# A change to a kernel

A Trainium2 kernel in raw Bass. Each change is traced through the code before it is run; then its result is given, and at the end why.

## The inputs

The reference program's inputs, by name, type and shape:

~~~text
dense_ctx: float32 [512, 16]
ids: int32 [512, 26]
tbl_0: float32 [12500, 32]
tbl_1: float32 [12500, 32]
tbl_2: float32 [1000, 32]
tbl_3: float32 [125000, 32]
tbl_4: float32 [12500, 32]
tbl_5: float32 [125000, 32]
tbl_6: float32 [1000, 32]
tbl_7: float32 [1000, 32]
tbl_8: float32 [12500, 32]
tbl_9: float32 [1000, 32]
tbl_10: float32 [1250, 32]
tbl_11: float32 [12500, 32]
tbl_12: float32 [125000, 32]
tbl_13: float32 [125000, 32]
tbl_14: float32 [1250, 32]
tbl_15: float32 [125000, 32]
tbl_16: float32 [1000, 32]
tbl_17: float32 [12500, 32]
tbl_18: float32 [1250, 32]
tbl_19: float32 [125000, 32]
tbl_20: float32 [12500, 32]
tbl_21: float32 [1250, 32]
tbl_22: float32 [125000, 32]
tbl_23: float32 [1250, 32]
tbl_24: float32 [1250, 32]
tbl_25: float32 [1250, 32]
W_top1: float32 [272, 512]
b_top1: float32 [512]
W_top2: float32 [512, 256]
b_top2: float32 [256]
W_top3: float32 [256, 1]
L0_rec_W1: float32 [128, 26, 26]
L0_rec_b1: float32 [128]
L0_rec_W2: float32 [128, 128, 26]
L0_rec_b2: float32 [128]
~~~

## The kernel

This version passes the check below.

~~~python
from contextlib import ExitStack
import concourse.bass as bass
from concourse import mybir
F32 = mybir.dt.float32
I32 = mybir.dt.int32
ALU = mybir.AluOpType
ACT = mybir.ActivationFunctionType
P = 128
EMB = 32
FIELDS = 26
HALF = FIELDS // 2
SHIFTS = HALF // 2 + 1
WRAP = SHIFTS - 1
HPAIR = HALF * SHIFTS
PAIRS = 2 * HPAIR + 1
C1 = PAIRS - P
ONE = FIELDS
JW = FIELDS + 1
H = 128
BATCH = 512
TILES = BATCH // P
QUADS = 4
GROUPS = P // QUADS
GSTEP = 4
STEPS = GROUPS // GSTEP
NSTEP = GSTEP * QUADS
COL_A = P + 96
COL_B = COL_A + HALF + WRAP
PCOLS = COL_B + HALF + WRAP
M1 = 96 + HALF
PARTS = [(0, 13, COL_A), (13, 20, COL_B), (20, 26, COL_B + 7)]
D_CTX = 16
N_TOP1 = 512
N_TOP2 = 256
MT1 = N_TOP1 // P
MT2 = N_TOP2 // P
def dlrm_tower(nc, dense_ctx, ids, tables, W_top1, b_top1, W_top2, b_top2, W_top3, W1, b1, W2, b2, out):
    with ExitStack() as ctx:
        def sb(name, shape, dt=F32):
            return ctx.enter_context(nc.sbuf_tensor(name, shape, dt))
        def sem(name):
            return ctx.enter_context(nc.semaphore(name))
        w1 = sb("w1", [P, FIELDS, FIELDS])
        w2 = sb("w2", [P, H, FIELDS])
        wt1 = sb("wt1", [P, 2, N_TOP1])
        wt1c = sb("wt1c", [D_CTX, N_TOP1])
        wt2 = sb("wt2", [P, MT1, N_TOP2])
        vec = sb("vec", [10, P])
        dctx = sb("dctx", [P, TILES, D_CTX])
        ident = sb("ident", [P, P])
        ones = sb("ones", [P, P])
        vecT = sb("vecT", [P, 10])
        b2x32 = sb("b2x32", [P, 1])
        dctxT = sb("dctxT", [D_CTX, BATCH])
        w2t = sb("w2t", [P, FIELDS, H])
        w1ab = sb("w1ab", [P, HALF, HALF])
        w1s = sb("w1s", [P, PAIRS])
        ct = [sb(f"ct{s}", [P, HALF, HALF, HALF]) for s in range(2)]
        cross = sb("cross", [P, FIELDS, PAIRS])
        v0 = sb("v0", [P, FIELDS, H])
        v1 = sb("v1", [P, HALF, H])
        w1sT0 = sb("w1sT0", [P, H])
        w1sT1 = sb("w1sT1", [64, H])
        wabT = sb("wabT", [P, HALF, H])
        idx = [sb(f"idx{i}", [P, FIELDS], I32) for i in range(2)]
        rows = sb("rows", [P, FIELDS, EMB])
        prod = sb("prod", [P, GROUPS, PCOLS])
        diag = sb("diag", [P, GROUPS, JW, QUADS])
        t0 = sb("t0", [P, JW, P])
        t1 = sb("t1", [P, HALF + 1, P])
        gram = sb("gram", [P, HALF, P])
        z = [sb(f"z{i}", [P, P]) for i in range(2)]
        zc = sb("zc", [D_CTX, P])
        h1 = sb("h1", [P, MT1, P])
        h2 = sb("h2", [P, MT2, P])
        y = sb("y", [1, BATCH])
        bank = [ctx.enter_context(nc.psum_tensor(f"bank{i}", [P, 512], F32)) for i in range(8)]
        MOM = [(bank[0], bank[1]), (bank[2], bank[3])]
        Z1, Z2, L1, L2 = bank[4], bank[5], bank[6], bank[7]
        SETUP_BANKS = 6
        s_w1, s_w2, s_vec, s_ctx, s_wt = (sem(n) for n in ("s_w1", "s_w2", "s_vec", "s_ctx", "s_wt"))
        s_idx = [sem(f"s_idx{i}") for i in range(2)]
        s_got = [sem(f"s_got{i}") for i in range(3)]
        s_ident = sem("s_ident")
        s_pad = sem("s_pad")
        s_dv = sem("s_dv")
        s_w1s = sem("s_w1s")
        s_cross = sem("s_cross")
        s_su = sem("s_su")
        s_sf = sem("s_sf")
        s_turn = [sem(f"s_turn{i}") for i in range(3)]
        s_dup = sem("s_dup")
        s_diag = sem("s_diag")
        s_pa = sem("s_pa")
        s_pb = sem("s_pb")
        s_mom = sem("s_mom")
        s_e1 = sem("s_e1")
        s_e0 = sem("s_e0")
        s_eg = sem("s_eg")
        s_z = sem("s_z")
        s_zs = sem("s_zs")
        s_zc = sem("s_zc")
        s_l1 = sem("s_l1")
        s_h1 = sem("s_h1")
        s_l2 = sem("s_l2")
        s_h2 = sem("s_h2")
        s_l3 = sem("s_l3")
        s_y = sem("s_y")
        s_out = sem("s_out")
        s_go = sem("s_go")
        setup = [("vec", 0, 1), ("ctx", 0, TILES)]
        setup += [("w2t", j, min(4, FIELDS - j)) for j in range(0, FIELDS, 4)]
        setup += [("ctA", x, min(3, HALF - x)) for x in range(0, HALF, 3)]
        setup += [("ctB", x, min(3, HALF - x)) for x in range(0, HALF, 3)]
        setup += [("wabT", x, min(4, HALF - x)) for x in range(0, HALF, 4)]
        setup += [("w1sT", 0, 2)]
        setup += [("v0", j, min(4, FIELDS - j)) for j in range(0, FIELDS, 4)]
        setup += [("v1", j, min(4, FIELDS - j)) for j in range(0, FIELDS, 4)]
        where = {}
        for q, (kind, first, n) in enumerate(setup):
            where[kind, first] = q + 1
        done = {kind: where[kind, first] for kind, first, n in setup}
        block = ctx.enter_context(nc.Block())
        @block.sync
        def _(sp):
            ids_v = ids.rearrange("(t p) f -> t p f", p=P)
            for i in range(2):
                sp.dma_start(idx[i][:], ids_v[i]).then_inc(s_idx[i], 16)
            sp.dma_start(w2[:], W2).then_inc(s_w2, 16)
            sp.dma_start(w1[:], W1).then_inc(s_w1, 16)
            sp.dma_start(wt1[:], W_top1[0:2 * H, :].rearrange("(c p) n -> p c n", p=P)).then_inc(s_wt, 16)
            sp.dma_start(wt1c[:], W_top1[2 * H:2 * H + D_CTX, :]).then_inc(s_wt, 16)
            sp.dma_start(wt2[:], W_top2.rearrange("(c p) n -> p c n", p=P)).then_inc(s_wt, 16)
            for i in range(2):
                for part, (f0, f1, _) in enumerate(PARTS):
                    sp.wait_ge(s_got[part], 16 * (f1 - f0) * (i + 1))
                sp.dma_start(idx[i][:], ids_v[2 + i]).then_inc(s_idx[i], 16)
            sp.wait_ge(s_y, TILES)
            sp.dma_start(out.rearrange("(o b) c -> o (b c)", o=1), y[:]).then_inc(s_out, 16)
            sp.wait_ge(s_out, 16)
        @block.gpsimd
        def _(pool):
            nc.gpsimd.memset(ones[:], 1.0).then_inc(s_ident, 1)
            pool.wait_ge(s_ident, 1)
            nc.gpsimd.affine_select(out=ident[:], in_=ones[:], compare_op=ALU.is_equal, fill=0.0, base=0,
                                    pattern=[[-1, P]], channel_multiplier=1).then_inc(s_ident, 1)
            with nc.gpsimd.Fori(0, TILES // 2) as u:
                for i in range(2):
                    pool.wait_ge(s_idx[i], u * 16 + 16)
                    for part, (f0, f1, _) in enumerate(PARTS):
                        pool.wait_ge(s_turn[part], u * 2 + i + 1)
                        pool.sem_inc(s_go, 1)
                        for f in range(f0, f1):
                            pool.indirect_dma_start(
                                rows[:, f, :], None, tables[f],
                                bass.IndirectOffsetOnAxis(ap=idx[i][:, f:f + 1], axis=0)).then_inc(s_got[part], 16)
        @block.tensor
        def _(pe):
            pe.sem_inc(s_mom, STEPS)
            pe.sem_inc(s_z, 1)
            pe.sem_inc(s_l1, 1)
            pe.wait_ge(s_ident, 2)
            for q, (kind, x0, n) in enumerate(setup):
                ps = bank[q % SETUP_BANKS]
                if q >= SETUP_BANKS:
                    pe.wait_ge(s_sf, q - SETUP_BANKS + 1)
                if kind == "vec":
                    pe.wait_ge(s_vec, 80)
                    mm = nc.tensor.transpose(ps[:, 0:10], vec[:], ident[0:10, 0:10])
                elif kind == "ctx":
                    pe.wait_ge(s_ctx, 16)
                    for i in range(n):
                        mm = nc.tensor.transpose(ps[0:D_CTX, i * P:(i + 1) * P], dctx[:, i, :], ident[:])
                elif kind == "w2t":
                    if x0 == 0:
                        pe.wait_ge(s_w2, 16)
                    for i in range(n):
                        mm = nc.tensor.transpose(ps[:, i * H:(i + 1) * H], w2[:, :, x0 + i], ident[:])
                elif kind in ("ctA", "ctB"):
                    if x0 == 0:
                        pe.wait_ge(s_w1s, 1)
                        pe.wait_ge(s_sf, done["w2t"])
                    lo = 0 if kind == "ctA" else HALF
                    rhs = w1ab[:] if kind == "ctA" else w1ab[:].rearrange("h b a -> h a b")
                    for i in range(n):
                        mm = nc.tensor.matmul(ps[:, i * HALF * HALF:(i + 1) * HALF * HALF], w2t[:, lo + x0 + i, :], rhs,
                                              start=True, stop=True)
                elif kind == "wabT":
                    for i in range(n):
                        mm = nc.tensor.transpose(ps[0:HALF, i * H:(i + 1) * H], w1ab[:, x0 + i, :], ident[:])
                elif kind == "w1sT":
                    pe.wait_ge(s_w1s, 2)
                    nc.tensor.transpose(ps[:, 0:H], w1s[:, 0:P], ident[:])
                    mm = nc.tensor.transpose(ps[0:C1, H:2 * H], w1s[:, P:PAIRS], ident[:])
                elif kind == "v0":
                    if x0 == 0:
                        pe.wait_ge(s_cross, 1)
                    for i in range(n):
                        cols = slice(i * H, (i + 1) * H)
                        nc.tensor.matmul(ps[:, cols], w1s[:, 0:P], w2t[:, x0 + i, :], start=True, stop=False)
                        mm = nc.tensor.matmul(ps[:, cols], cross[:, x0 + i, 0:P], ident[:], start=False, stop=True)
                elif kind == "v1":
                    for i in range(n):
                        cols = slice(i * H, (i + 1) * H)
                        adds = x0 + i < HALF
                        mm = nc.tensor.matmul(ps[0:C1, cols], w1s[:, P:PAIRS], w2t[:, x0 + i, :], start=True, stop=not adds)
                        if adds:
                            mm = nc.tensor.matmul(ps[0:C1, cols], cross[:, x0 + i, P:PAIRS], ident[:],
                                                  start=False, stop=True)
                mm.then_inc(s_su, 1)
            pe.wait_ge(s_sf, len(setup))
            pe.wait_ge(s_pad, 1)
            pe.wait_ge(s_wt, 48)
            with nc.tensor.Fori(0, TILES) as t:
                pe.wait_ge(s_diag, t * 12 + 12)
                pe.wait_ge(s_pa, t + 1)
                for s in range(STEPS):
                    m0, m1 = MOM[s % 2]
                    pe.wait_ge(s_pb, t * STEPS + s + 1)
                    if s >= 2:
                        pe.wait_ge(s_e0, t * STEPS + s - 1)
                        pe.wait_ge(s_eg, t * STEPS + s - 1)
                    for g in range(GSTEP):
                        G = s * GSTEP + g
                        mov = diag[:, G, :, :].rearrange("p j r -> p (j r)")
                        nc.tensor.matmul(m0[:, g * P:g * P + JW * QUADS], prod[:, G, 0:P], mov, start=True, stop=True)
                        mm = nc.tensor.matmul(m1[0:M1, g * P:g * P + JW * QUADS], prod[:, G, P:P + M1], mov,
                                              start=True, stop=True)
                    mm.then_inc(s_mom, 1)
                pe.wait_ge(s_e0, t * STEPS + STEPS)
                for j in range(FIELDS):
                    nc.tensor.matmul(Z2[:, 0:P], v0[:, j, :], t0[:, j, :], start=j == 0, stop=False)
                nc.tensor.matmul(Z1[:, 0:P], w1sT0[:], t0[:, ONE, :], start=True, stop=False)
                for s in range(HALF):
                    nc.tensor.matmul(Z2[:, 0:P], v1[0:64 + C1, s, :], t1[0:64 + C1, s, :], start=False,
                                     stop=s == HALF - 1)
                nc.tensor.matmul(Z1[:, 0:P], w1sT1[0:C1, :], t1[0:C1, HALF, :], start=False, stop=False)
                pe.wait_ge(s_eg, t * STEPS + STEPS)
                for b in range(HALF):
                    mm = nc.tensor.matmul(Z1[:, 0:P], wabT[96:96 + HALF, b, :], gram[96:96 + HALF, b, :],
                                          start=False, stop=b == HALF - 1)
                mm.then_inc(s_z, 1)
                pe.wait_ge(s_zs, t * 2 + 2)
                pe.wait_ge(s_zc, t + 1)
                for m in range(MT1):
                    cols = slice(m * P, (m + 1) * P)
                    nc.tensor.matmul(L1[:, cols], wt1c[:, cols], zc[:], start=True, stop=False)
                    nc.tensor.matmul(L1[:, cols], wt1[:, 0, cols], z[0][:], start=False, stop=False)
                    mm = nc.tensor.matmul(L1[:, cols], wt1[:, 1, cols], z[1][:], start=False, stop=True)
                mm.then_inc(s_l1, 1)
                pe.wait_ge(s_h1, t * MT1 + MT1)
                for m in range(MT2):
                    cols = slice(m * P, (m + 1) * P)
                    for c in range(MT1):
                        mm = nc.tensor.matmul(L2[:, cols], wt2[:, c, cols], h1[:, c, :], start=c == 0, stop=c == MT1 - 1)
                mm.then_inc(s_l2, 1)
                pe.wait_ge(s_h2, t * MT2 + MT2)
                for c in range(MT2):
                    mm = nc.tensor.matmul(L1[0:1, 0:P], vecT[:, 8 + c:9 + c], h2[:, c, :], start=c == 0, stop=c == MT2 - 1)
                mm.then_inc(s_l3, 1)
        @block.scalar
        def _(act):
            act.dma_start(vec[0:1, :], b1.rearrange("(o n) -> o n", o=1)).then_inc(s_vec, 16)
            act.dma_start(vec[1:2, :], b2.rearrange("(o n) -> o n", o=1)).then_inc(s_vec, 16)
            act.dma_start(vec[2:6, :], b_top1.rearrange("(o n) -> o n", n=P)).then_inc(s_vec, 16)
            act.dma_start(vec[6:8, :], b_top2.rearrange("(o n) -> o n", n=P)).then_inc(s_vec, 16)
            act.dma_start(vec[8:10, :], W_top3.rearrange("(o n) c -> o (n c)", n=P)).then_inc(s_vec, 16)
            act.dma_start(dctx[:], dense_ctx.rearrange("(t p) c -> p t c", p=P)).then_inc(s_ctx, 16)
            for q, (kind, x0, n) in enumerate(setup):
                ps = bank[q % SETUP_BANKS]
                act.wait_ge(s_su, q + 1)
                if kind == "vec":
                    ins = nc.scalar.copy(vecT[:], ps[:, 0:10])
                elif kind == "ctx":
                    ins = nc.scalar.copy(dctxT[:], ps[0:D_CTX, 0:BATCH])
                elif kind == "w2t":
                    ins = nc.scalar.copy(w2t[:, x0:x0 + n, :], ps[:, 0:n * H].rearrange("p (j h) -> p j h", h=H))
                elif kind in ("ctA", "ctB"):
                    ins = nc.scalar.copy(ct[kind == "ctB"][:, x0:x0 + n, :, :].rearrange("p x b a -> p (x b a)"),
                                         ps[:, 0:n * HALF * HALF])
                elif kind == "wabT":
                    ins = nc.scalar.copy(wabT[96:96 + HALF, x0:x0 + n, :],
                                         ps[0:HALF, 0:n * H].rearrange("p (j h) -> p j h", h=H))
                elif kind == "w1sT":
                    nc.scalar.copy(w1sT0[:], ps[:, 0:H])
                    ins = nc.scalar.copy(w1sT1[0:C1, :], ps[0:C1, H:2 * H])
                elif kind == "v0":
                    ins = nc.scalar.copy(v0[:, x0:x0 + n, :], ps[:, 0:n * H].rearrange("p (j h) -> p j h", h=H))
                elif kind == "v1":
                    if x0 == 0:
                        act.wait_ge(s_pad, 1)
                    both = ps[0:C1, 0:n * H].rearrange("p (s o h) -> p s o h", o=2, h=H)
                    half = slice(x0 // 2, x0 // 2 + n // 2)
                    nc.scalar.copy(v1[0:C1, half, :], both[:, :, 0, :])
                    ins = nc.scalar.copy(v1[64:64 + C1, half, :], both[:, :, 1, :])
                ins.then_inc(s_sf, 1)
            with nc.scalar.Fori(0, TILES) as t:
                act.wait_ge(s_mom, t * STEPS + STEPS)
                act.wait_ge(s_pad, 1)
                for part, (f0, f1, col) in enumerate(PARTS):
                    act.wait_ge(s_turn[part], t + 2)
                    for r in range(QUADS):
                        q = slice(32 * r, 32 * r + 32)
                        nc.scalar.copy(diag[q, :, f0:f1, r], prod[q, :, col:col + f1 - f0]).then_inc(s_diag, 1)
                for s in range(STEPS):
                    m0, m1 = MOM[s % 2]
                    n = slice(s * NSTEP, (s + 1) * NSTEP)
                    act.wait_ge(s_mom, t * STEPS + STEPS + s + 1)
                    if s == 0:
                        act.wait_ge(s_z, t + 1)
                    def view(m, p, j0, j1, step):
                        return m[0:p, :].rearrange("p (g j r) -> p j g r", g=GSTEP, r=QUADS)[:, j0:j1:step]
                    def dst(x, p0, p, js):
                        return x[p0:p0 + p, js, n].rearrange("p j (g r) -> p j g r", r=QUADS)
                    nc.scalar.copy(dst(t1, 0, C1, slice(0, HALF + 1)), view(m1, C1, 0, JW, 2))
                    nc.scalar.copy(dst(t1, 64, C1, slice(0, HALF)), view(m1, C1, 1, JW, 2)).then_inc(s_e1, 1)
                    nc.scalar.copy(dst(t0, 0, P, slice(0, JW)), view(m0, P, 0, JW, 1)).then_inc(s_e0, 1)
                act.wait_ge(s_l1, t + 2)
                for m in range(MT1):
                    nc.scalar.activation(h1[:, m, :], L1[:, m * P:(m + 1) * P], ACT.Relu,
                                         bias=vecT[:, 2 + m:3 + m]).then_inc(s_h1, 1)
                act.wait_ge(s_l2, t + 1)
                for m in range(MT2):
                    nc.scalar.activation(h2[:, m, :], L2[:, m * P:(m + 1) * P], ACT.Relu,
                                         bias=vecT[:, 6 + m:7 + m]).then_inc(s_h2, 1)
        @block.vector
        def _(dve):
            chain = [0]
            def link(ins):
                chain[0] += 1
                ins.then_inc(s_dv, 1)
            def linked():
                dve.wait_ge(s_dv, chain[0])
            for part in range(3):
                dve.sem_inc(s_turn[part], 1)
            link(nc.vector.memset(prod[:, :, PAIRS:COL_A], 0.0))
            link(nc.vector.memset(prod[:, :, PAIRS - 1], 1.0))
            link(nc.vector.memset(diag[:], 0.0))
            link(nc.vector.memset(t1[32:64, :, :], 0.0))
            link(nc.vector.memset(v1[32:64, :, :], 0.0))
            linked()
            for r in range(QUADS):
                ins = nc.vector.memset(diag[32 * r:32 * r + 32, :, ONE, r], 1.0)
            ins.then_inc(s_pad, 1)
            dve.wait_ge(s_w1, 16)
            nc.vector.tensor_tensor(w1ab[:], w1[:, 0:HALF, HALF:FIELDS].rearrange("h a b -> h b a"),
                                    w1[:, HALF:FIELDS, 0:HALF], ALU.add).then_inc(s_w1s, 1)
            w1f = w1[:].rearrange("h i l -> h (i l)")
            step = FIELDS + 1
            def diagonal(i, l, n):
                a = i * FIELDS + l
                return w1f[:, a:a + (n - 1) * step + 1:step]
            for side in range(2):
                o = side * HALF
                for d in range(SHIFTS):
                    c = side * HPAIR + d * HALF
                    if d == 0:
                        nc.vector.tensor_copy(w1s[:, c:c + HALF], diagonal(o, o, HALF))
                        continue
                    k = HALF - d
                    nc.vector.tensor_tensor(w1s[:, c:c + k], diagonal(o, o + d, k), diagonal(o + d, o, k), ALU.add)
                    nc.vector.tensor_tensor(w1s[:, c + k:c + HALF], diagonal(o + k, o, d), diagonal(o, o + k, d), ALU.add)
            dve.wait_ge(s_sf, where["vec", 0])
            nc.vector.tensor_scalar(b2x32[:], vecT[:, 1:2], float(EMB), None, ALU.mult)
            nc.vector.tensor_copy(w1s[:, PAIRS - 1:PAIRS], vecT[:, 0:1]).then_inc(s_w1s, 1)
            link(nc.vector.memset(cross[:, 0:HALF, 0:HPAIR], 0.0))
            link(nc.vector.memset(cross[:, HALF:FIELDS, HPAIR:P], 0.0))
            link(nc.vector.memset(cross[:, 0:HALF, PAIRS - 1], 0.0))
            for side in range(2):
                dve.wait_ge(s_sf, done["ctB" if side else "ctA"])
                js = slice(HALF, FIELDS) if side == 0 else slice(0, HALF)
                for d in range(SHIFTS):
                    for i0, n, up in ((0, HALF - d, d), (HALF - d, d, d - HALF)):
                        if n == 0:
                            continue
                        c = side * HPAIR + d * HALF + i0
                        dest = cross[:, js, c:c + n]
                        one = skew(ct[side], i0 + up, i0, n)
                        if d == 0:
                            nc.vector.tensor_copy(dest, one)
                        else:
                            ins = nc.vector.tensor_tensor(dest, one, skew(ct[side], i0, i0 + up, n), ALU.add)
            ins.then_inc(s_cross, 1)
            with nc.vector.Fori(0, TILES) as t:
                dve.wait_ge(s_mom, t * STEPS + STEPS)
                for part, (f0, f1, col) in enumerate(PARTS):
                    dve.wait_ge(s_got[part], (t + 1) * (16 * (f1 - f0)))
                    nc.vector.transpose(prod[:, :, col:col + f1 - f0].rearrange("p g f -> p f g"),
                                        rows[:, f0:f1, :]).then_inc(s_turn[part], 1)
                    if part == 0:
                        dve.wait_ge(s_turn[0], t + 2)
                        nc.vector.tensor_copy(prod[:, :, COL_A + HALF:COL_A + HALF + WRAP],
                                              prod[:, :, COL_A:COL_A + WRAP]).then_inc(s_dup, 1)
                        dve.wait_ge(s_dup, t * 2 + 1)
                        products(nc.vector, prod, 0, GROUPS, COL_A, 0).then_inc(s_pa, 1)
                    if part == 1:
                        dve.wait_ge(s_turn[1], t + 2)
                        nc.vector.tensor_copy(prod[:, :, COL_B + HALF:COL_B + HALF + WRAP],
                                              prod[:, :, COL_B:COL_B + WRAP]).then_inc(s_dup, 1)
                dve.wait_ge(s_turn[2], t + 2)
                dve.wait_ge(s_dup, t * 2 + 2)
                for s in range(STEPS + 2):
                    if s < STEPS:
                        products(nc.vector, prod, s * GSTEP, GSTEP, COL_B, HPAIR).then_inc(s_pb, 1)
                    if s >= 2:
                        m1 = MOM[s % 2][1]
                        dve.wait_ge(s_mom, t * STEPS + STEPS + s - 1)
                        dve.wait_ge(s_e1, t * STEPS + s - 1)
                        if s == 2:
                            dve.wait_ge(s_z, t + 1)
                        n = slice((s - 2) * NSTEP, (s - 1) * NSTEP)
                        nc.vector.tensor_copy(
                            gram[96:96 + HALF, :, n].rearrange("p j (g r) -> p j g r", r=QUADS),
                            m1[96:96 + HALF, :].rearrange("p (g j r) -> p j g r", g=GSTEP, r=QUADS)[:, HALF:FIELDS]
                        ).then_inc(s_eg, 1)
                dve.wait_ge(s_l1, t + 1)
                nc.vector.tensor_copy(zc[:].rearrange("p (g r) -> p r g", r=QUADS),
                                      dctxT[:, bass.ds(t * P, P)].rearrange("p (r g) -> p r g", r=QUADS)).then_inc(s_zc, 1)
                dve.wait_ge(s_z, t + 2)
                nc.vector.tensor_copy(z[0][:], Z1[:, 0:P]).then_inc(s_zs, 1)
                nc.vector.tensor_scalar(z[1][:], Z2[:, 0:P], b2x32[:, 0:1], None, ALU.add).then_inc(s_zs, 1)
                dve.wait_ge(s_l3, t + 1)
                nc.vector.tensor_copy(y[0:1, bass.ds(t * P, P)].rearrange("p (r g) -> p r g", r=QUADS),
                                      L1[0:1, 0:P].rearrange("p (g r) -> p r g", r=QUADS)).then_inc(s_y, 1)
def skew(ct, x, a, n):
    return with_dims(ct[:, x, :, a:a + 1], [HALF, HALF], [HALF * HALF + 1, n])
def with_dims(ap, *dims):
    return bass.AP(tensor=ap.tensor, offset=ap.offset, ap=[list(ap.ap[0])] + [list(d) for d in dims])
def products(eng, prod, g0, groups, col, pair0):
    dst = prod[:, g0:g0 + groups, pair0:pair0 + HPAIR].rearrange("p g (d i) -> p g d i", i=HALF)
    start = prod[:, g0:g0 + groups, col:col + HALF]
    left = with_dims(start, [PCOLS, groups], [0, SHIFTS], [1, HALF])
    right = with_dims(start, [PCOLS, groups], [1, SHIFTS], [1, HALF])
    return eng.tensor_tensor(dst, left, right, ALU.mult)
NAMES = (["dense_ctx", "ids"] + [f"tbl_{i}" for i in range(FIELDS)]
         + ["W_top1", "b_top1", "W_top2", "b_top2", "W_top3", "L0_rec_W1", "L0_rec_b1", "L0_rec_W2", "L0_rec_b2"])
def kernel(**inputs):
    import numpy as _np
    import concourse.bacc as _bacc
    from concourse import mybir as _mybir
    from concourse.bass_utils import run_bass_kernel_spmd as _run
    nc = _bacc.Bacc("TRN2", target_bir_lowering=False, num_devices=1)
    arrays, aps = {}, {}
    for name in NAMES:
        a = _np.ascontiguousarray(inputs[name])
        arrays[f"in_{name}_dram"] = a
        aps[name] = nc.dram_tensor(f"in_{name}_dram", a.shape, _mybir.dt.from_np(a.dtype), kind="ExternalInput").ap()
    out = nc.dram_tensor("out_0_dram", (BATCH, 1), _mybir.dt.float32, kind="ExternalOutput").ap()
    dlrm_tower(nc, aps["dense_ctx"], aps["ids"], [aps[f"tbl_{i}"] for i in range(FIELDS)],
               aps["W_top1"], aps["b_top1"], aps["W_top2"], aps["b_top2"], aps["W_top3"],
               aps["L0_rec_W1"], aps["L0_rec_b1"], aps["L0_rec_W2"], aps["L0_rec_b2"], out)
    r = _run(nc, [arrays], core_ids=[0])
    return r.results[0]["out_0_dram"]
~~~

## The check

Each version is built for the chip and then run in the instruction-level simulator with its race detector on. The run must end, and the outputs must be finite and agree with the reference within bounds. A version can fail by a data race, a semaphore race, a deadlock, NaN or inf, wrong values, a read of memory that it has not written, or a refusal by the build. The simulator fills memory that was never written with NaN and refuses most reads of bytes that still belong to an earlier tile. The race detector takes semaphore waits and drains, with what follows from them, as order. Queue order serves between TensorE's matmuls and transposes, except in the row-tile case below; on another engine it does not order a compute instruction's write after an earlier compute instruction's read, whatever the distance. It also counts as data races, when nothing orders them, two engines on one PSUM bank and 32-partition quadrant, reads included; two matmuls from different row tiles of one tiling mode into one bank and quadrant; and two Pool instructions in which different Q7 cores both read or both write the same 16 partitions, the cores being counted from each operand's start partition. A wait on an engine's compute instruction covers its earlier compute instructions. Most reads of SBUF or PSUM bytes last written under another tensor's name are refused, padding included.

## Change 1, to the kernel above

~~~diff
--- before.py
+++ after.py
@@ -24,7 +24,9 @@
 GSTEP = 4
 STEPS = GROUPS // GSTEP
 NSTEP = GSTEP * QUADS
+COL_A2 = P + 64
 COL_A = P + 96
+GB = HALF - HALF // 2
 COL_B = COL_A + HALF + WRAP
 PCOLS = COL_B + HALF + WRAP
 M1 = 96 + HALF
@@ -61,16 +63,15 @@
         v1 = sb("v1", [P, HALF, H])
         w1sT0 = sb("w1sT0", [P, H])
         w1sT1 = sb("w1sT1", [64, H])
-        wabT = sb("wabT", [P, HALF, H])
+        wabT = sb("wabT", [P, GB, H])
         idx = [sb(f"idx{i}", [P, FIELDS], I32) for i in range(2)]
         rows = sb("rows", [P, FIELDS, EMB])
         prod = sb("prod", [P, GROUPS, PCOLS])
         diag = sb("diag", [P, GROUPS, JW, QUADS])
         t0 = sb("t0", [P, JW, P])
         t1 = sb("t1", [P, HALF + 1, P])
-        gram = sb("gram", [P, HALF, P])
+        gram = sb("gram", [P, GB, P])
         z = [sb(f"z{i}", [P, P]) for i in range(2)]
-        zc = sb("zc", [D_CTX, P])
         h1 = sb("h1", [P, MT1, P])
         h2 = sb("h2", [P, MT2, P])
         y = sb("y", [1, BATCH])
@@ -99,7 +100,6 @@
         s_eg = sem("s_eg")
         s_z = sem("s_z")
         s_zs = sem("s_zs")
-        s_zc = sem("s_zc")
         s_l1 = sem("s_l1")
         s_h1 = sem("s_h1")
         s_l2 = sem("s_l2")
@@ -108,10 +108,10 @@
         s_y = sem("s_y")
         s_out = sem("s_out")
         s_go = sem("s_go")
-        setup = [("vec", 0, 1), ("ctx", 0, TILES)]
-        setup += [("w2t", j, min(4, FIELDS - j)) for j in range(0, FIELDS, 4)]
+        setup = [("w2t", j, min(4, FIELDS - j)) for j in range(0, FIELDS, 4)]
         setup += [("ctA", x, min(3, HALF - x)) for x in range(0, HALF, 3)]
         setup += [("ctB", x, min(3, HALF - x)) for x in range(0, HALF, 3)]
+        setup += [("vec", 0, 1), ("ctx", 0, TILES)]
         setup += [("wabT", x, min(4, HALF - x)) for x in range(0, HALF, 4)]
         setup += [("w1sT", 0, 2)]
         setup += [("v0", j, min(4, FIELDS - j)) for j in range(0, FIELDS, 4)]
@@ -126,7 +126,7 @@
             ids_v = ids.rearrange("(t p) f -> t p f", p=P)
             for i in range(2):
                 sp.dma_start(idx[i][:], ids_v[i]).then_inc(s_idx[i], 16)
-            sp.dma_start(w2[:], W2).then_inc(s_w2, 16)
+            sp.dma_start(w2[:, 0:H // 2, :], W2[:, 0:H // 2, :]).then_inc(s_w2, 16)
             sp.dma_start(w1[:], W1).then_inc(s_w1, 16)
             sp.dma_start(wt1[:], W_top1[0:2 * H, :].rearrange("(c p) n -> p c n", p=P)).then_inc(s_wt, 16)
             sp.dma_start(wt1c[:], W_top1[2 * H:2 * H + D_CTX, :]).then_inc(s_wt, 16)
@@ -158,7 +158,6 @@
         def _(pe):
             pe.sem_inc(s_mom, STEPS)
             pe.sem_inc(s_z, 1)
-            pe.sem_inc(s_l1, 1)
             pe.wait_ge(s_ident, 2)
             for q, (kind, x0, n) in enumerate(setup):
                 ps = bank[q % SETUP_BANKS]
@@ -173,7 +172,7 @@
                         mm = nc.tensor.transpose(ps[0:D_CTX, i * P:(i + 1) * P], dctx[:, i, :], ident[:])
                 elif kind == "w2t":
                     if x0 == 0:
-                        pe.wait_ge(s_w2, 16)
+                        pe.wait_ge(s_w2, 32)
                     for i in range(n):
                         mm = nc.tensor.transpose(ps[:, i * H:(i + 1) * H], w2[:, :, x0 + i], ident[:])
                 elif kind in ("ctA", "ctB"):
@@ -211,7 +210,7 @@
             pe.wait_ge(s_sf, len(setup))
             pe.wait_ge(s_pad, 1)
             pe.wait_ge(s_wt, 48)
-            with nc.tensor.Fori(0, TILES) as t:
+            def moments(t):
                 pe.wait_ge(s_diag, t * 12 + 12)
                 pe.wait_ge(s_pa, t + 1)
                 for s in range(STEPS):
@@ -227,39 +226,57 @@
                         mm = nc.tensor.matmul(m1[0:M1, g * P:g * P + JW * QUADS], prod[:, G, P:P + M1], mov,
                                               start=True, stop=True)
                     mm.then_inc(s_mom, 1)
+            def z2_first(t):
                 pe.wait_ge(s_e0, t * STEPS + STEPS)
                 for j in range(FIELDS):
                     nc.tensor.matmul(Z2[:, 0:P], v0[:, j, :], t0[:, j, :], start=j == 0, stop=False)
-                nc.tensor.matmul(Z1[:, 0:P], w1sT0[:], t0[:, ONE, :], start=True, stop=False)
+            def z2_rest_z1(t):
                 for s in range(HALF):
                     nc.tensor.matmul(Z2[:, 0:P], v1[0:64 + C1, s, :], t1[0:64 + C1, s, :], start=False,
                                      stop=s == HALF - 1)
-                nc.tensor.matmul(Z1[:, 0:P], w1sT1[0:C1, :], t1[0:C1, HALF, :], start=False, stop=False)
+                nc.tensor.matmul(Z1[:, 0:P], w1sT1[0:C1, :], t1[0:C1, HALF, :], start=True, stop=False)
+                nc.tensor.matmul(Z1[:, 0:P], w1sT0[:], t0[:, ONE, :], start=False, stop=False)
                 pe.wait_ge(s_eg, t * STEPS + STEPS)
-                for b in range(HALF):
-                    mm = nc.tensor.matmul(Z1[:, 0:P], wabT[96:96 + HALF, b, :], gram[96:96 + HALF, b, :],
-                                          start=False, stop=b == HALF - 1)
+                for b in range(GB):
+                    mm = nc.tensor.matmul(Z1[:, 0:P], wabT[64:96 + HALF, b, :], gram[64:96 + HALF, b, :],
+                                          start=False, stop=b == GB - 1)
                 mm.then_inc(s_z, 1)
+            def mlp1(t):
                 pe.wait_ge(s_zs, t * 2 + 2)
-                pe.wait_ge(s_zc, t + 1)
                 for m in range(MT1):
                     cols = slice(m * P, (m + 1) * P)
-                    nc.tensor.matmul(L1[:, cols], wt1c[:, cols], zc[:], start=True, stop=False)
+                    nc.tensor.matmul(L1[:, cols], wt1c[:, cols], dctxT[:, bass.ds(t * P, P)], start=True, stop=False)
                     nc.tensor.matmul(L1[:, cols], wt1[:, 0, cols], z[0][:], start=False, stop=False)
                     mm = nc.tensor.matmul(L1[:, cols], wt1[:, 1, cols], z[1][:], start=False, stop=True)
                 mm.then_inc(s_l1, 1)
+            def mlp2(t):
                 pe.wait_ge(s_h1, t * MT1 + MT1)
                 for m in range(MT2):
                     cols = slice(m * P, (m + 1) * P)
                     for c in range(MT1):
                         mm = nc.tensor.matmul(L2[:, cols], wt2[:, c, cols], h1[:, c, :], start=c == 0, stop=c == MT1 - 1)
                 mm.then_inc(s_l2, 1)
+            def mlp3(t):
                 pe.wait_ge(s_h2, t * MT2 + MT2)
                 for c in range(MT2):
                     mm = nc.tensor.matmul(L1[0:1, 0:P], vecT[:, 8 + c:9 + c], h2[:, c, :], start=c == 0, stop=c == MT2 - 1)
                 mm.then_inc(s_l3, 1)
+            moments(0)
+            z2_first(0)
+            z2_rest_z1(0)
+            with nc.tensor.Fori(1, TILES) as t:
+                moments(t)
+                mlp1(t - 1)
+                z2_first(t)
+                mlp2(t - 1)
+                z2_rest_z1(t)
+                mlp3(t - 1)
+            mlp1(TILES - 1)
+            mlp2(TILES - 1)
+            mlp3(TILES - 1)
         @block.scalar
         def _(act):
+            act.dma_start(w2[:, H // 2:H, :], W2[:, H // 2:H, :]).then_inc(s_w2, 16)
             act.dma_start(vec[0:1, :], b1.rearrange("(o n) -> o n", o=1)).then_inc(s_vec, 16)
             act.dma_start(vec[1:2, :], b2.rearrange("(o n) -> o n", o=1)).then_inc(s_vec, 16)
             act.dma_start(vec[2:6, :], b_top1.rearrange("(o n) -> o n", n=P)).then_inc(s_vec, 16)
@@ -272,15 +289,22 @@
                 if kind == "vec":
                     ins = nc.scalar.copy(vecT[:], ps[:, 0:10])
                 elif kind == "ctx":
-                    ins = nc.scalar.copy(dctxT[:], ps[0:D_CTX, 0:BATCH])
+                    ins = nc.scalar.copy(dctxT[:].rearrange("c (t g r) -> c t r g", t=TILES, r=QUADS),
+                                         ps[0:D_CTX, 0:BATCH].rearrange("c (t r g) -> c t r g", t=TILES, r=QUADS))
                 elif kind == "w2t":
                     ins = nc.scalar.copy(w2t[:, x0:x0 + n, :], ps[:, 0:n * H].rearrange("p (j h) -> p j h", h=H))
                 elif kind in ("ctA", "ctB"):
                     ins = nc.scalar.copy(ct[kind == "ctB"][:, x0:x0 + n, :, :].rearrange("p x b a -> p (x b a)"),
                                          ps[:, 0:n * HALF * HALF])
                 elif kind == "wabT":
-                    ins = nc.scalar.copy(wabT[96:96 + HALF, x0:x0 + n, :],
-                                         ps[0:HALF, 0:n * H].rearrange("p (j h) -> p j h", h=H))
+                    if x0 == 0:
+                        act.wait_ge(s_pad, 1)
+                    src = ps[0:HALF, 0:n * H].rearrange("p (j h) -> p j h", h=H)
+                    lo = max(0, min(n, GB - x0))
+                    if lo:
+                        ins = nc.scalar.copy(wabT[64:64 + HALF, x0:x0 + lo, :], src[:, 0:lo, :])
+                    if lo < n:
+                        ins = nc.scalar.copy(wabT[96:96 + HALF, x0 + lo - GB:x0 + n - GB, :], src[:, lo:n, :])
                 elif kind == "w1sT":
                     nc.scalar.copy(w1sT0[:], ps[:, 0:H])
                     ins = nc.scalar.copy(w1sT1[0:C1, :], ps[0:C1, H:2 * H])
@@ -294,14 +318,14 @@
                     nc.scalar.copy(v1[0:C1, half, :], both[:, :, 0, :])
                     ins = nc.scalar.copy(v1[64:64 + C1, half, :], both[:, :, 1, :])
                 ins.then_inc(s_sf, 1)
-            with nc.scalar.Fori(0, TILES) as t:
+            def fill_diag(t):
                 act.wait_ge(s_mom, t * STEPS + STEPS)
-                act.wait_ge(s_pad, 1)
                 for part, (f0, f1, col) in enumerate(PARTS):
                     act.wait_ge(s_turn[part], t + 2)
                     for r in range(QUADS):
                         q = slice(32 * r, 32 * r + 32)
                         nc.scalar.copy(diag[q, :, f0:f1, r], prod[q, :, col:col + f1 - f0]).then_inc(s_diag, 1)
+            def copy_moments(t):
                 for s in range(STEPS):
                     m0, m1 = MOM[s % 2]
                     n = slice(s * NSTEP, (s + 1) * NSTEP)
@@ -315,7 +339,12 @@
                     nc.scalar.copy(dst(t1, 0, C1, slice(0, HALF + 1)), view(m1, C1, 0, JW, 2))
                     nc.scalar.copy(dst(t1, 64, C1, slice(0, HALF)), view(m1, C1, 1, JW, 2)).then_inc(s_e1, 1)
                     nc.scalar.copy(dst(t0, 0, P, slice(0, JW)), view(m0, P, 0, JW, 1)).then_inc(s_e0, 1)
-                act.wait_ge(s_l1, t + 2)
+            def copy_z(t):
+                act.wait_ge(s_z, t + 2)
+                nc.scalar.copy(z[0][:], Z1[:, 0:P]).then_inc(s_zs, 1)
+                nc.scalar.activation(z[1][:], Z2[:, 0:P], ACT.Identity, bias=b2x32[:, 0:1]).then_inc(s_zs, 1)
+            def mlp(t):
+                act.wait_ge(s_l1, t + 1)
                 for m in range(MT1):
                     nc.scalar.activation(h1[:, m, :], L1[:, m * P:(m + 1) * P], ACT.Relu,
                                          bias=vecT[:, 2 + m:3 + m]).then_inc(s_h1, 1)
@@ -323,6 +352,18 @@
                 for m in range(MT2):
                     nc.scalar.activation(h2[:, m, :], L2[:, m * P:(m + 1) * P], ACT.Relu,
                                          bias=vecT[:, 6 + m:7 + m]).then_inc(s_h2, 1)
+                act.wait_ge(s_l3, t + 1)
+                nc.scalar.copy(y[0:1, bass.ds(t * P, P)].rearrange("p (r g) -> p r g", r=QUADS),
+                               L1[0:1, 0:P].rearrange("p (g r) -> p r g", r=QUADS)).then_inc(s_y, 1)
+            fill_diag(0)
+            copy_moments(0)
+            with nc.scalar.Fori(1, TILES) as t:
+                fill_diag(t)
+                copy_z(t - 1)
+                copy_moments(t)
+                mlp(t - 1)
+            copy_z(TILES - 1)
+            mlp(TILES - 1)
         @block.vector
         def _(dve):
             chain = [0]
@@ -334,6 +375,8 @@
             for part in range(3):
                 dve.sem_inc(s_turn[part], 1)
             link(nc.vector.memset(prod[:, :, PAIRS:COL_A], 0.0))
+            link(nc.vector.memset(wabT[64:P, :, :], 0.0))
+            link(nc.vector.memset(gram[96:P, GB - 1, :], 0.0))
             link(nc.vector.memset(prod[:, :, PAIRS - 1], 1.0))
             link(nc.vector.memset(diag[:], 0.0))
             link(nc.vector.memset(t1[32:64, :, :], 0.0))
@@ -391,6 +434,7 @@
                         dve.wait_ge(s_turn[0], t + 2)
                         nc.vector.tensor_copy(prod[:, :, COL_A + HALF:COL_A + HALF + WRAP],
                                               prod[:, :, COL_A:COL_A + WRAP]).then_inc(s_dup, 1)
+                        nc.vector.tensor_copy(prod[:, :, COL_A2:COL_A2 + HALF], prod[:, :, COL_A:COL_A + HALF])
                         dve.wait_ge(s_dup, t * 2 + 1)
                         products(nc.vector, prod, 0, GROUPS, COL_A, 0).then_inc(s_pa, 1)
                     if part == 1:
@@ -409,19 +453,12 @@
                         if s == 2:
                             dve.wait_ge(s_z, t + 1)
                         n = slice((s - 2) * NSTEP, (s - 1) * NSTEP)
-                        nc.vector.tensor_copy(
-                            gram[96:96 + HALF, :, n].rearrange("p j (g r) -> p j g r", r=QUADS),
-                            m1[96:96 + HALF, :].rearrange("p (g j r) -> p j g r", g=GSTEP, r=QUADS)[:, HALF:FIELDS]
-                        ).then_inc(s_eg, 1)
-                dve.wait_ge(s_l1, t + 1)
-                nc.vector.tensor_copy(zc[:].rearrange("p (g r) -> p r g", r=QUADS),
-                                      dctxT[:, bass.ds(t * P, P)].rearrange("p (r g) -> p r g", r=QUADS)).then_inc(s_zc, 1)
-                dve.wait_ge(s_z, t + 2)
-                nc.vector.tensor_copy(z[0][:], Z1[:, 0:P]).then_inc(s_zs, 1)
-                nc.vector.tensor_scalar(z[1][:], Z2[:, 0:P], b2x32[:, 0:1], None, ALU.add).then_inc(s_zs, 1)
-                dve.wait_ge(s_l3, t + 1)
-                nc.vector.tensor_copy(y[0:1, bass.ds(t * P, P)].rearrange("p (r g) -> p r g", r=QUADS),
-                                      L1[0:1, 0:P].rearrange("p (g r) -> p r g", r=QUADS)).then_inc(s_y, 1)
+                        for p0, p, b0, b1_ in ((64, 32, 0, GB), (96, HALF, GB, HALF)):
+                            ins = nc.vector.tensor_copy(
+                                gram[p0:p0 + p, 0:b1_ - b0, n].rearrange("p j (g r) -> p j g r", r=QUADS),
+                                m1[p0:p0 + p, :].rearrange("p (g j r) -> p j g r", g=GSTEP,
+                                                           r=QUADS)[:, HALF + b0:HALF + b1_])
+                        ins.then_inc(s_eg, 1)
 def skew(ct, x, a, n):
     return with_dims(ct[:, x, :, a:a + 1], [HALF, HALF], [HALF * HALF + 1, n])
 def with_dims(ap, *dims):
~~~

### Trace

1. Hunks in order.
- Constants: `COL_A2` = 192, `GB` = 7; `C1` = 55, `PAIRS` = 183, `COL_A` = 224, `M1` = 109.
- `wabT`, `gram` shrink to 7 slabs; `zc`, `s_zc` go.
- `setup`: `w2t`, `ctA`, `ctB` precede `vec`, `ctx`.
- `w2` loads in two halves (SP, ACT); PE waits `s_w2` ≥ 32.
- The pre-increment of `s_l1` goes.
- PE loop split and pipelined; Z1 order changed; contraction over partitions 64:109; `mlp1` reads `dctxT`.
- ACT: permuted `dctxT` copy, split `wabT` copy, takes over `z` and `y`; pipelined.
- DVE: two memsets, a copy to `COL_A2`, two `gram` copies per step; tail removed.

2. Setup order. New indices q: `w2t` 0–6, `ctA` 7–11, `ctB` 12–16, `vec` 17, `ctx` 18, `wabT` 19–22, `w1sT` 23, `v0` 24–30, `v1` 31–37. Is there a cycle? DVE waits `s_sf` ≥ 18 before the second `s_w1s` increment, needed at q=23; q=17 needs only `s_vec`. `ctA` needs `s_w1s` ≥ 1, given before that wait. `s_cross` needs `s_sf` 12 and 17 and is used at q=24. No cycle. `s_w2` ≥ 32 is the full count of both halves. `wabT` transposes read `w1ab` after PE's `s_w1s` ≥ 1 wait at q=7.

3. `wabT` writes. x0=0: lo=4, slabs 0:4 at 64:77. x0=4: lo=3, slabs 4:7 at 64:77, and b=7 to slab 0 at 96:109. x0=8: lo=0, slabs 1:5. x0=12: n=1, slab 5. The memset of `wabT[64:P]` is linked before `s_pad`, and `act.wait_ge(s_pad, 1)` at x0=0 orders the copies after it; that wait also replaces the one dropped from `fill_diag`. Partitions 77:96 and slab 6 at 96:109 stay zero.

4. `gram` contents. m1 partition p comes from `prod` column 128+p. Partitions 64:77 are columns 192:205, the new copy; 77:96 are columns 205:224, zeroed by `memset(prod[:, :, PAIRS:COL_A], 0.0)`. First copy: 64:96, j 13:20, slabs 0:7. Second: 96:109, j 20:26, slabs 0:6. Slab 6 at 96:128 is memset. All of 64:109 is written and pairs with step 3. `t1` reads only m1 0:55, so the new columns do not reach it.

5. The new `prod` copy. It follows `dve.wait_ge(s_turn[0], t + 2)` for its source. Its write follows the memset through `linked()` and PE's earlier reads through `dve.wait_ge(s_mom, t * STEPS + STEPS)`. It carries no increment, but `products(...)` after it increments `s_pa`, which `moments` waits on, and a wait covers the engine's earlier instructions. `products` writes columns 0:91 and reads 224:243, disjoint from 192:205.

6. PSUM quadrants of m1. DVE now reads 64:96 and 96:109; ACT reads 0:55, quadrants 0 and 1. Disjoint. PE rewrites m1 after `s_eg`, which sits on the last copy, and `s_e0`.

7. Z1 row tiles. Order now: `w1sT1[0:C1]` (55 rows from partition 0, `start=True`), `w1sT0` (128 rows), `pe.wait_ge(s_eg, ...)`, then `wabT[64:96 + HALF]` (45 rows from partition 64). Before the change the last group had 13 rows from 96, a 32-row tile, a different tiling mode from the 55-row matmul. Now 55 and 45 rows both take a 64-row tile: positions 0 and 64 of one mode, both writing bank 4, columns 0:128, all quadrants. The Trainium skill, "PSUM — Partial Sum Buffer", states that different row tiles cannot access one bank together and software must synchronise them; the check says queue order does not serve across row tiles. Does a wait order them?
- The 55-row matmul has no increment; the next PE increment is `s_z`, after the 45-row group.
- `s_eg` ≥ 8t+8 comes from DVE, which waited `s_mom` ≥ 8t+16, `s_e1` and `s_z` ≥ t+1. All lie before this tile's 55-row matmul in PE order.
- The only thing between is the 128-row matmul, joined to each neighbour by queue order alone. The check names waits and drains, with what follows from them, as order; whether a full-array matmul in between separates two row tiles, the Trainium skill does not say.
No semaphore or drain closes this pair, first issued in `z2_rest_z1(0)`. Across tiles the reverse pair is closed: `s_z` → `copy_z(t-1)` → `s_zs` wait in `mlp1(t-1)`, ahead of `z2_rest_z1(t)`. Z2 has 128 and 119 rows from partition 0, one tile.

8. Pipeline progress. t=1: PE `moments(1)` needs `s_diag` ≥ 24 from `fill_diag(1)` (`s_mom` ≥ 16, `s_turn` ≥ 3). ACT `copy_z(0)` waits `s_z` ≥ 2, given by `z2_rest_z1(0)`. `copy_moments(1)` feeds `s_e0` up to 16. `mlp1(0)` waits `s_zs` ≥ 2; ACT `mlp(0)` waits `s_l1` ≥ 1, matching the removed pre-increment. `mlp2(0)` waits `s_h1` ≥ 4, `mlp3(0)` waits `s_h2` ≥ 2. DVE at t=2 waits `s_z` ≥ 3 from `z2_rest_z1(1)`, which needs only `s_eg` ≥ 16. Tail: `s_z` 5, `s_zs` 8, `s_l1` 4, `s_y` 4. No deadlock.

9. Buffer reuse.
- Z2: `z2_first(t)` follows the `s_zs` ≥ 2t wait in `mlp1(t-1)`.
- `z`: `copy_z(t)` waits `s_z` ≥ t+2, raised after `mlp1(t-1)` in PE order.
- L1: `mlp1(t)` must follow ACT's `y` copy of t-1. ACT order is `mlp(t-1)`, `fill_diag(t+1)`, `copy_z(t)`; the `s_zs` wait covers it, also at the tail (`mlp(2)`, `copy_z(3)`). `mlp3` follows ACT's L1 reads through `s_h2`.
- `h1`, `h2`: written after `s_l1`, `s_l2` ≥ t+1, later in PE order than the previous readers.
- L2: `mlp2(t)` waits `s_h1` of t, after ACT's L2 reads of t-1.
- `t0`, `t1`, `gram`: rewritten after `s_z` ≥ t+1.
- MOM at s=0,1 of tile t: `s_e0` and `s_eg` ≥ 8t were waited in tile t-1.

10. Moved reads. `b2x32` is written by DVE before the second `s_w1s` increment; PE waits for it at q=23 and ACT waits `s_su` ≥ 24, so `copy_z` is ordered. `dctxT` is written at q=18, covered by `pe.wait_ge(s_sf, len(setup))`; column g·4+r takes sample r·32+g, as `zc` did. Its slice start is now a loop-register value on a matmul operand; the builder's handling is not printed, and no verdict rests on it. `wt1c` has 16 rows at partition 0; nothing else of that mode writes L1.

11. Weighing. Values, initialisation and semaphore counts hold. The one open item is step 7: two 64-row tiles at 0 and 64 into Z1 with only queue order through a 128-row matmul between them, met on every schedule in tile 0. The reordering places that matmul between them, and a detector that treats it as a separator would let the run pass, every other access being closed by a quoted wait. Since no wait or drain orders the pair, the forecast is a PSUM row-tile race on bank 4, with a pass a close second.

Verdict before the run: it fails with a data race (chance of passing: 45 in 100).

### Result

The version failed with a data race.

~~~text
PsumBankConflict: PSUM bank conflict (core 0): PE WRITE(bank4) and the earlier PE WRITE(bank4) both use PSUM bank 4, partitions 0-31, and nothing orders them: the earlier instruction is PE instruction #267 and engine PE is only synchronized with PE instructions through #227. PSUM collision: two Tensor Engine matmuls from different row tiles (stationary operands at SBUF partitions 0 and 64, tiling mode 64x128) write the same PSUM bank quadrant (partitions 0-127 and 0-127) without ordering. The PE array runs different row tiles of one tiling mode concurrently; on trn2 this is NRT error 1004 (PSUM_COLLISION) at 4 or more fp32 columns per matmul and silently wrong sums at 1-2 columns.
Prior Instruction I-600 :  PE Matmult out=[dt.float32@bank4_set:[[512, 128], [1, 128]]] in=[dt.float32@t1_set+1664:[[1792, 55], [1, 128]], dt.float32@w1sT1_set:[[128, 55], [1, 128]]] start_tensor_calc=True stop_tensor_calc=False tile_size=(64, 128) tile_position=(0, 0) 
Current Instruction I-603 :  PE Matmult wait:S[s_eg]>=8 out=[dt.float32@bank4_set:[[512, 128], [1, 128]]] in=[dt.float32@gram_set+57344:[[896, 45], [1, 128]], dt.float32@wabT_set+57344:[[896, 45], [1, 128]]] start_tensor_calc=False stop_tensor_calc=False tile_size=(64, 128) tile_position=(64, 0) 
~~~

## Trying a fix

Step 7 found it: prior I-600 is the 55-row `w1sT1` matmul at partition 0, current I-603 the 45-row `wabT` matmul at 64. Its `s_eg` ≥ 8 leaves PE (#267) synchronized only through #227. The repair needs a completion count on the first, awaited before the second.

~~~diff
--- before.py
+++ after.py
@@ -100,4 +100,5 @@
         s_eg = sem("s_eg")
         s_z = sem("s_z")
+        s_row = sem("s_row")
         s_zs = sem("s_zs")
         s_l1 = sem("s_l1")
@@ -235,7 +236,8 @@
                     nc.tensor.matmul(Z2[:, 0:P], v1[0:64 + C1, s, :], t1[0:64 + C1, s, :], start=False,
                                      stop=s == HALF - 1)
-                nc.tensor.matmul(Z1[:, 0:P], w1sT1[0:C1, :], t1[0:C1, HALF, :], start=True, stop=False)
+                nc.tensor.matmul(Z1[:, 0:P], w1sT1[0:C1, :], t1[0:C1, HALF, :], start=True, stop=False).then_inc(s_row, 1)
                 nc.tensor.matmul(Z1[:, 0:P], w1sT0[:], t0[:, ONE, :], start=False, stop=False)
                 pe.wait_ge(s_eg, t * STEPS + STEPS)
+                pe.wait_ge(s_row, t + 1)
                 for b in range(GB):
                     mm = nc.tensor.matmul(Z1[:, 0:P], wabT[64:96 + HALF, b, :], gram[64:96 + HALF, b, :],
~~~

`s_row` rises once per tile on the 55-row matmul, and the wait for t + 1 stands between it and the 45-row group, so every tile's pair is ordered. The increment comes earlier in PE order than its wait and needs nothing later, so no deadlock follows. Accumulation order and values stay. The reverse pair remains closed through `s_z` and `s_zs`. The remaining risk is a fault inside the pipelined loops, of which the run had not yet reached PE's, such as the register-sliced `dctxT` operand. Chance of passing: 88 in 100.

The patched version passed the check.

The pass confirms that a PE wait on PE's own `s_row` orders the two row tiles, and that the check finds no second fault; the patched version was not run on a chip. The patch cures the fault and keeps the reordering. It gives up only issuing the `wabT` group before the 55-row matmul completes. In "leaves PE (#267)", #267 is I-600's number.

## Why change 1 failed

The rule is in the message and in the Trainium skill, "PSUM — Partial Sum Buffer": different row tiles must not access one bank at the same time, and software must synchronise them. Before the change the partner had 13 rows from partition 96, likely a 32-row mode, which the same-mode rule does not count. The page reports error 1004 on a chip for such pairs at 4 or more columns; harm to this kernel was not run.

The trace in hindsight. Steps 7 and 11 decided it, and their finding holds. The result settles their doubt: the detector does not take the 128-row matmul as a separator. Step 9's claim on L1 holds: ACT issues the `y` copy of t-1 after `mlp3(t-1)` and before `copy_z(t)`, so the `s_zs` wait covers it. Step 7's 32-row mode for the old 13-row group was inferred, not printed. Step 10 left the register slice of `dctxT` open; the build accepted it, and the patched version passed with it.

To carry over. When a change moves or widens a matmul's contraction partitions, work out the row-tile size and position of every matmul writing the same PSUM bank and quadrant. Two of one tiling mode at different row positions need a semaphore wait or drain between them, or a merge into one tile; a full-array matmul in between does not satisfy the check.
